# A change to a kernel

A Trainium2 kernel in Tile for eight cores. Each change is traced through the code before it is run; then its result is given, and at the end why.

## The inputs

The reference program's inputs, by name, type and shape, before any split over the cores:

~~~text
x: bfloat16 [16, 128, 32, 32]
L0_conv_w_qkv: bfloat16 [1536, 128]
L0_conv_b_qkv: bfloat16 [1536]
L0_conv_w_out: bfloat16 [128, 512]
L0_conv_b_out: bfloat16 [128]
L1_conv_w1: bfloat16 [128, 128, 3, 3]
L1_conv_w2: bfloat16 [128, 128, 3, 3]
L1_conv_gamma1: bfloat16 [128]
L1_conv_beta1: bfloat16 [128]
L1_conv_gamma2: bfloat16 [128]
L1_conv_beta2: bfloat16 [128]
~~~

## The kernel

This version passes the check below.

~~~python
import concourse.bass as bass
import concourse.tile as tile
from concourse import mybir
from concourse.masks import make_identity
F32 = mybir.dt.float32
BF = mybir.dt.bfloat16
ALU = mybir.AluOpType
AF = mybir.ActivationFunctionType
AX = mybir.AxisListType
GROUPS = [list(range(8))]
MAGIC = 12582912.0
def input_shard_spec():
    return {"x": (("core_a", "core_b", "hbm"), None, None, None)}
def kernel(tc, ins, outs):
    nc = tc.nc
    x, out = ins["x"], outs[0]
    wqkv, bqkv = ins["L0_conv_w_qkv"], ins["L0_conv_b_qkv"]
    wout, bout = ins["L0_conv_w_out"], ins["L0_conv_b_out"]
    NH, C, N, MT = 4, 128, 1024, 8
    SC = 128 ** -0.5
    with tc.sbuf_pool(name="const", bufs=1) as cp, tc.sbuf_pool(name="work", bufs=2) as wp, \
         tc.sbuf_pool(name="pp", bufs=3) as ppool:
        xb = cp.tile([128, 2, N], BF, name="xb")
        wq = cp.tile([128, 12, 128], BF, name="wq")
        wo = cp.tile([128, 512], BF, name="wo")
        bq = cp.tile([12, 128], BF, name="bq")
        wc = [cp.tile([128, 1152], BF, name=f"wc{i}") for i in range(2)]
        ident = cp.tile([128, 128], BF, name="ident")
        vec = cp.tile([128, 5], BF, name="vec")
        w_r = wqkv.rearrange("(j p) c -> p j c", p=128)
        nc.sync.dma_start(out=wq[:, 0:3], in_=w_r[:, 0:3])
        nc.scalar.dma_start(out=xb[:, 0], in_=x[0].rearrange("c h w -> c (h w)"))
        nc.sync.dma_start(out=bq[:], in_=bqkv.rearrange("(j p) -> j p", p=128))
        nc.sync.dma_start(out=wo[:], in_=wout[:, :])
        nc.sync.dma_start(out=wq[:, 3:12], in_=w_r[:, 3:12])
        nc.sync.dma_start(out=xb[:, 1], in_=x[1].rearrange("c h w -> c (h w)"))
        for i, k in enumerate(("L1_conv_w1", "L1_conv_w2")):
            nc.sync.dma_start(out=wc[i][:], in_=ins[k].rearrange("o i h w -> o (i h w)"))
        for i, k in enumerate(("L0_conv_b_out", "L1_conv_gamma1", "L1_conv_beta1", "L1_conv_gamma2", "L1_conv_beta2")):
            nc.gpsimd.dma_start(out=vec[:, i:i + 1], in_=ins[k].rearrange("(p o) -> p o", o=1))
        make_identity(nc, ident[:])
        apad = [cp.tile([128, 34, 34], BF, name=f"apad{i}") for i in range(2)]
        bpad = [cp.tile([128, 34, 34], BF, name=f"bpad{i}") for i in range(2)]
        for t in apad + bpad:
            nc.gpsimd.memset(t[:], 128.0)
        vwa = cp.tile([128, 2, MT, NH, 129], BF, name="vwa")
        nc.gpsimd.memset(vwa[:, :, :, :, 128:129], 1.0)
        x1f = cp.tile([128, 2, N], F32, name="x1f")
        x1b = cp.tile([128, 2, N], BF, name="x1b")
        with tc.psum_pool(name="ps_s", bufs=2) as pss, tc.psum_pool(name="ps_u", bufs=1) as psu, \
             tc.psum_pool(name="ps_m", bufs=1) as psm:
            A = cp.tile([128, NH, 128], BF, name="A")
            WV = cp.tile([128, NH * 128], BF, name="WV")
            woT = cp.tile([128, NH, 128], BF, name="woT")
            bT = cp.tile([128, 12], BF, name="bT")
            tb = cp.tile([128, NH], F32, name="tb")
            yc = cp.tile([128, 1], F32, name="yc")
            pm = psm.tile([128, 512], BF, name="pm_b", tag="m")
            nc.tensor.transpose(pm[:, 0:12], bq[:], ident[0:12, 0:12])
            nc.vector.tensor_copy(out=bT[:], in_=pm[:, 0:12])
            pm = psm.tile([128, 512], F32, name="pm_a", tag="m")
            for h in range(NH):
                nc.tensor.matmul(pm[:, h * 128:(h + 1) * 128], wq[:, 3 * h], wq[:, 3 * h + 1], start=True, stop=True)
            nc.vector.tensor_copy(out=A[:], in_=pm[:].rearrange("p (h c) -> p h c", h=NH))
            pm = psm.tile([128, 512], F32, name="pm_tb", tag="m")
            for h in range(NH):
                nc.tensor.matmul(pm[:, h:h + 1], wq[:, 3 * h + 1], bT[:, 3 * h:3 * h + 1], start=True, stop=True)
            nc.vector.tensor_copy(out=tb[:], in_=pm[:, 0:NH])
            pm = psm.tile([128, 512], BF, name="pm_w", tag="m")
            wov = wo[:].rearrange("o (d h) -> o d h", h=NH)
            for h in range(NH):
                nc.tensor.transpose(pm[:, h * 128:(h + 1) * 128], wov[:, :, h], ident[:])
            nc.vector.tensor_copy(out=woT[:], in_=pm[:].rearrange("p (h c) -> p h c", h=NH))
            pm = psm.tile([128, 512], F32, name="pm_wv", tag="m")
            for h in range(NH):
                nc.tensor.matmul(pm[:, h * 128:(h + 1) * 128], wq[:, 3 * h + 2], woT[:, h], start=True, stop=True)
            nc.vector.tensor_copy(out=WV[:], in_=pm[:])
            pm = psm.tile([128, 512], F32, name="pm_y", tag="m")
            for h in range(NH):
                nc.tensor.matmul(pm[:, 0:1], woT[:, h], bT[:, 3 * h + 2:3 * h + 3], start=(h == 0), stop=(h == NH - 1))
            nc.vector.tensor_tensor(out=yc[:], in0=pm[:, 0:1], in1=vec[:, 0:1], op=ALU.add)
            for b in range(2):
                for mt in range(MT):
                    pm = psm.tile([128, 512], F32, name="pm_vw", tag="m")
                    nc.tensor.matmul(pm[:], xb[:, b, mt * 128:(mt + 1) * 128], WV[:], start=True, stop=True)
                    nc.vector.tensor_copy(out=vwa[:, b, mt, :, 0:128], in_=pm[:].rearrange("p (h c) -> p h c", h=NH))
                acc = wp.tile([128, MT, 128], F32, name="acc")
                accb = wp.tile([128, MT, 128], BF, name="accb")
                for h in range(NH):
                    t = wp.tile([128, N], BF, name="t")
                    for j in range(2):
                        pm = psm.tile([128, 512], F32, name="pm_t", tag="m")
                        nc.tensor.matmul(pm[:], A[:, h], xb[:, b, j * 512:(j + 1) * 512], start=True, stop=True)
                        nc.vector.tensor_scalar(out=t[:, j * 512:(j + 1) * 512], in0=pm[:], scalar1=tb[:, h:h + 1], scalar2=None, op0=ALU.add)
                    us = [psu.tile([128, 3, 129], F32, name=f"u{g}") for g in range(3)]
                    for mt in range(MT):
                        s = pss.tile([128, N], F32, name="s")
                        for j in range(2):
                            nc.tensor.matmul(s[:, j * 512:(j + 1) * 512], xb[:, b, mt * 128:(mt + 1) * 128], t[:, j * 512:(j + 1) * 512], start=True, stop=True)
                        p = ppool.tile([128, N], BF, name="p")
                        nc.scalar.activation(out=p[:], in_=s[:], func=AF.Exp, scale=SC)
                        for nt in range(MT):
                            nc.tensor.matmul(us[nt // 3][:, nt % 3], p[:, nt * 128:(nt + 1) * 128], vwa[:, b, mt, h], start=(mt == 0 and nt % 3 == 0), stop=(mt == MT - 1), skip_group_check=True)
                    rc = wp.tile([128, MT], F32, name="rc")
                    for nt in range(MT):
                        u = us[nt // 3]
                        nc.vector.reciprocal(out=rc[:, nt:nt + 1], in_=u[:, nt % 3, 128:129])
                        if h == 0:
                            nc.vector.tensor_scalar(out=acc[:, nt], in0=u[:, nt % 3, 0:128], scalar1=rc[:, nt:nt + 1], scalar2=None, op0=ALU.mult)
                        else:
                            dst = accb if h == NH - 1 else acc
                            nc.vector.scalar_tensor_tensor(out=dst[:, nt], in0=u[:, nt % 3, 0:128], scalar=rc[:, nt:nt + 1], in1=acc[:, nt], op0=ALU.mult, op1=ALU.add)
                for j in range(2):
                    pm = psm.tile([128, 512], BF, name="pm_tr", tag="m")
                    for k in range(4):
                        nc.tensor.transpose(pm[:, k * 128:(k + 1) * 128], accb[:, j * 4 + k], ident[:])
                    nc.vector.scalar_tensor_tensor(out=x1f[:, b, j * 512:(j + 1) * 512], in0=pm[:], scalar=yc[:], in1=xb[:, b, j * 512:(j + 1) * 512], op0=ALU.add, op1=ALU.add)
                    q = wp.tile([128, 512], BF, name="q")
                    nc.vector.tensor_scalar(out=q[:], in0=x1f[:, b, j * 512:(j + 1) * 512], scalar1=15.0, scalar2=128.0, op0=ALU.mult, op1=ALU.add)
                    nc.vector.tensor_scalar(out=apad[b][:, 1 + j * 16:17 + j * 16, 1:33], in0=q[:].rearrange("p (a c) -> p a c", c=32), scalar1=128.0, scalar2=143.0, op0=ALU.max, op1=ALU.min)
                nc.gpsimd.tensor_copy(out=x1b[:, b], in_=x1f[:, b])
        wT = [cp.tile([128, 9, 128], BF, name=f"wT{i}") for i in range(2)]
        al = []
        from concourse import bass_isa
        with tc.psum_pool(name="ps_w", bufs=1) as psw, tc.psum_pool(name="ps_c", bufs=1) as psc:
            for i in range(2):
                mx = cp.tile([128, 1], F32, name=f"mx{i}")
                nc.vector.tensor_reduce(out=mx[:], in_=wc[i][:], axis=AX.X, op=ALU.max, apply_absolute_value=True)
                a_ = cp.tile([128, 1], F32, name=f"al{i}")
                nc.gpsimd.partition_all_reduce(a_[:], mx[:], 128, bass_isa.ReduceOp.max)
                nc.vector.tensor_scalar(out=a_[:], in0=a_[:], scalar1=1e-12, scalar2=None, op0=ALU.add)
                al.append(a_)
                wf = wp.tile([128, 1152], F32, name="wf")
                rb = cp.tile([128, 1], BF, name=f"rb{i}")
                rr = cp.tile([128, 5], F32, name=f"rr{i}")
                r, rh, rl, e1, e2 = (rr[:, q:q + 1] for q in range(5))
                nc.vector.reciprocal(out=r, in_=a_[:])
                nc.vector.tensor_copy(out=rb[:], in_=r)
                nc.vector.tensor_copy(out=rh, in_=rb[:])
                nc.vector.tensor_tensor(out=rl, in0=r, in1=rh, op=ALU.subtract)
                nc.vector.tensor_scalar(out=e1, in0=rh, scalar1=a_[:], scalar2=1.0, op0=ALU.mult, op1=ALU.subtract)
                nc.vector.scalar_tensor_tensor(out=e2, in0=rl, scalar=a_[:], in1=e1, op0=ALU.mult, op1=ALU.add)
                nc.vector.tensor_scalar(out=e2, in0=e2, scalar1=r, scalar2=None, op0=ALU.mult)
                nc.vector.tensor_tensor(out=rl, in0=rl, in1=e2, op=ALU.subtract)
                nc.vector.tensor_scalar(out=wf[:], in0=wc[i][:], scalar1=rl, scalar2=None, op0=ALU.mult)
                nc.vector.scalar_tensor_tensor(out=wf[:], in0=wc[i][:], scalar=rh, in1=wf[:], op0=ALU.mult, op1=ALU.add)
                nc.vector.tensor_scalar(out=wf[:], in0=wf[:], scalar1=1.0, scalar2=-1.0, op0=ALU.min, op1=ALU.max)
                wqt = wp.tile([128, 9, 128], BF, name="wqt")
                nc.vector.tensor_scalar(out=wf[:], in0=wf[:], scalar1=7.0, scalar2=MAGIC, op0=ALU.mult, op1=ALU.add)
                nc.vector.tensor_scalar(out=wqt[:], in0=wf[:].rearrange("p (c t) -> p t c", t=9), scalar1=MAGIC, scalar2=None, op0=ALU.subtract)
                pw = psw.tile([128, 9, 128], BF, name="pw")
                for k in range(9):
                    nc.tensor.transpose(pw[:, k], wqt[:, k], ident[:])
                nc.vector.tensor_copy(out=wT[i][:], in_=pw[:])
            def conv(src, w, nm):
                st = cp.tile([128, 4, 6], F32, name=f"st_{nm}")
                accs = []
                for b in range(2):
                    for j in range(2):
                        ps = psc.tile([128, 512], F32, name=f"c{b}{j}")
                        for k in range(9):
                            dy, dx = divmod(k, 3)
                            nc.tensor.matmul(ps[:], w[:, k], src[b][:, j * 16 + dy:j * 16 + dy + 16, dx:dx + 32], start=(k == 0), stop=(k == 8))
                        nc.vector.bn_stats(out=st[:, 2 * b + j], in_=ps[:])
                        accs.append(ps)
                ag = cp.tile([128, 8, 24], F32, name=f"ag_{nm}")
                with tc.collective(replica_groups=GROUPS, shared_outs=[ag[:]], sems=1) as cc:
                    (recv,) = cc.sems
                    cc.remote_dma_broadcast_einops(ag[:], st[:].rearrange("p a b -> p (a b)"), remote_sem=recv, repeat="R p f -> S p R f")
                    cc.wait_inc(recv, 16, acquire=[ag[:]])
                mv = cp.tile([128, 2], F32, name=f"mv_{nm}")
                nc.vector.bn_aggr(out=mv[:], in_=ag[:].rearrange("p a b -> p (a b)"))
                return accs, mv
            def affine(mv, i, mul, add, nm):
                gm, bt = vec[:, 1 + 2 * i:2 + 2 * i], vec[:, 2 + 2 * i:3 + 2 * i]
                s = cp.tile([128, 8], F32, name=f"aff_{nm}")
                sc, sc2, r, k, b2 = (s[:, q:q + 1] for q in range(5))
                nc.vector.tensor_scalar(out=sc, in0=al[i][:], scalar1=1.0 / 105.0, scalar2=None, op0=ALU.mult)
                nc.vector.tensor_tensor(out=sc2, in0=sc, in1=sc, op=ALU.mult)
                nc.vector.tensor_scalar(out=b2, in0=bt, scalar1=mul, scalar2=add, op0=ALU.mult, op1=ALU.add)
                nc.vector.scalar_tensor_tensor(out=sc, in0=sc, scalar=mul, in1=gm, op0=ALU.mult, op1=ALU.mult)
                nc.vector.tensor_scalar(out=r, in0=mv[:, 1:2], scalar1=sc2, scalar2=1e-5, op0=ALU.mult, op1=ALU.add)
                nc.scalar.activation(out=r, in_=r, func=AF.Sqrt)
                nc.vector.reciprocal(out=r, in_=r)
                nc.vector.tensor_tensor(out=r, in0=r, in1=sc, op=ALU.mult)
                nc.vector.scalar_tensor_tensor(out=k, in0=mv[:, 0:1], scalar=r, in1=b2, op0=ALU.mult, op1=ALU.subtract)
                nc.vector.tensor_scalar(out=k, in0=k, scalar1=-1.0, scalar2=None, op0=ALU.mult)
                return r, k
            accs, mv = conv(apad, wT[0], "1")
            r, k = affine(mv, 0, 15.0, 128.0, "1")
            for b in range(2):
                for j in range(2):
                    q = wp.tile([128, 512], BF, name="q")
                    nc.scalar.activation(out=q[:], in_=accs[2 * b + j][:], func=AF.Identity, scale=r, bias=k)
                    nc.vector.tensor_scalar(out=bpad[b][:, 1 + j * 16:17 + j * 16, 1:33], in0=q[:].rearrange("p (a c) -> p a c", c=32), scalar1=128.0, scalar2=143.0, op0=ALU.max, op1=ALU.min)
            accs, mv = conv(bpad, wT[1], "2")
            r, k = affine(mv, 1, 1.0, 0.0, "2")
            fin = cp.tile([128, 2, N], BF, name="fin")
            for b in range(2):
                for j in range(2):
                    tmp = wp.tile([128, 512], F32, name="tmp")
                    nc.scalar.activation(out=tmp[:], in_=accs[2 * b + j][:], func=AF.Identity, scale=r, bias=k)
                    nc.vector.tensor_tensor(out=fin[:, b, j * 512:(j + 1) * 512], in0=tmp[:], in1=x1f[:, b, j * 512:(j + 1) * 512], op=ALU.add)
            ev = cp.tile([128, 8, 2 * N], BF, name="ev")
            with tc.collective(replica_groups=GROUPS, shared_outs=[ev[:]], sems=1) as cc:
                (recv,) = cc.sems
                cc.remote_dma_broadcast_einops(ev[:], fin[:].rearrange("p a b -> p (a b)"), remote_sem=recv, repeat="R p f -> S p R f")
                cc.wait_inc(recv, 16, acquire=[ev[:]])
            for g in range(4):
                eng = nc.sync if g % 2 == 0 else nc.scalar
                eng.dma_start(out=out[g * 4:(g + 1) * 4].rearrange("b c h w -> c b (h w)"), in_=ev[:, g * 2:(g + 1) * 2].rearrange("p r (b f) -> p (r b) f", b=2))
~~~

## The check

Each version is built for the chip and then run in the instruction-level simulator with its race detector on. The run must end, and the outputs must be finite and agree with the reference within bounds. A version can fail by a data race, a semaphore race, a deadlock, NaN or inf, wrong values, a read of memory that it has not written, or a refusal by the build. The simulator fills memory that was never written with NaN and refuses most reads of bytes that still belong to an earlier tile. Tile gives a tile its slot at its first write; tiles of one tag take their slots in the order in which the code first writes them, while other ready work may be reordered; a deadlock over slots is found when the kernel is built. The race detector takes semaphore waits and drains, with what follows from them, as order. Queue order serves between TensorE's matmuls and transposes, except in the row-tile case below; on another engine it does not order a compute instruction's write after an earlier compute instruction's read, whatever the distance. It also counts as data races, when nothing orders them, two engines on one PSUM bank and 32-partition quadrant, reads included; two matmuls from different row tiles of one tiling mode into one bank and quadrant; and two Pool instructions in which different Q7 cores both read or both write the same 16 partitions, the cores being counted from each operand's start partition. A wait on an engine's compute instruction covers its earlier compute instructions. Most reads of SBUF or PSUM bytes last written under another tensor's name are refused, padding included.

## Change 1, to the kernel above

~~~diff
--- before.py
+++ after.py
@@ -7,205 +7,339 @@
 ALU = mybir.AluOpType
 AF = mybir.ActivationFunctionType
 AX = mybir.AxisListType
+ET = mybir.EngineType
 GROUPS = [list(range(8))]
 MAGIC = 12582912.0
+NH, C, N, MT = 4, 128, 1024, 8
+SC = 128 ** -0.5
+NG = [(0, 3), (3, 3), (6, 2)]
+DEPTH = 3
 def input_shard_spec():
     return {"x": (("core_a", "core_b", "hbm"), None, None, None)}
 def kernel(tc, ins, outs):
     nc = tc.nc
+    with tc.sbuf_pool(name="const", bufs=1) as cp, tc.sbuf_pool(name="work", bufs=2) as wp, \
+         tc.sbuf_pool(name="pp", bufs=6) as ppool, tc.psum_pool(name="ps_s", bufs=4) as pss, \
+         tc.psum_pool(name="ps_u", bufs=2) as psu, tc.psum_pool(name="ps_m", bufs=2) as psm:
+        every = [cp.tile([128, 8, 2 * N], BF, name=n) for n in ("x1all", "rawall")]
+        ags = [cp.tile([128, 8, 3], F32, name=f"ag{i}") for i in range(2)]
+        with tc.collective(replica_groups=GROUPS, shared_outs=[t[:] for t in every + ags], sems=8) as cc:
+            with tc.manual_schedule(engines={ET.PE, ET.Activation, ET.DVE, ET.SP}):
+                _body(tc, nc, ins, outs, cp, wp, ppool, pss, psu, psm, every, ags, cc)
+def _body(tc, nc, ins, outs, cp, wp, ppool, pss, psu, psm, every, ags, cc):
     x, out = ins["x"], outs[0]
-    wqkv, bqkv = ins["L0_conv_w_qkv"], ins["L0_conv_b_qkv"]
-    wout, bout = ins["L0_conv_w_out"], ins["L0_conv_b_out"]
-    NH, C, N, MT = 4, 128, 1024, 8
-    SC = 128 ** -0.5
-    with tc.sbuf_pool(name="const", bufs=1) as cp, tc.sbuf_pool(name="work", bufs=2) as wp, \
-         tc.sbuf_pool(name="pp", bufs=3) as ppool:
-        xb = cp.tile([128, 2, N], BF, name="xb")
-        wq = cp.tile([128, 12, 128], BF, name="wq")
-        wo = cp.tile([128, 512], BF, name="wo")
-        bq = cp.tile([12, 128], BF, name="bq")
-        wc = [cp.tile([128, 1152], BF, name=f"wc{i}") for i in range(2)]
-        ident = cp.tile([128, 128], BF, name="ident")
-        vec = cp.tile([128, 5], BF, name="vec")
-        w_r = wqkv.rearrange("(j p) c -> p j c", p=128)
-        nc.sync.dma_start(out=wq[:, 0:3], in_=w_r[:, 0:3])
-        nc.scalar.dma_start(out=xb[:, 0], in_=x[0].rearrange("c h w -> c (h w)"))
-        nc.sync.dma_start(out=bq[:], in_=bqkv.rearrange("(j p) -> j p", p=128))
-        nc.sync.dma_start(out=wo[:], in_=wout[:, :])
-        nc.sync.dma_start(out=wq[:, 3:12], in_=w_r[:, 3:12])
-        nc.sync.dma_start(out=xb[:, 1], in_=x[1].rearrange("c h w -> c (h w)"))
-        for i, k in enumerate(("L1_conv_w1", "L1_conv_w2")):
-            nc.sync.dma_start(out=wc[i][:], in_=ins[k].rearrange("o i h w -> o (i h w)"))
-        for i, k in enumerate(("L0_conv_b_out", "L1_conv_gamma1", "L1_conv_beta1", "L1_conv_gamma2", "L1_conv_beta2")):
-            nc.gpsimd.dma_start(out=vec[:, i:i + 1], in_=ins[k].rearrange("(p o) -> p o", o=1))
-        make_identity(nc, ident[:])
-        apad = [cp.tile([128, 34, 34], BF, name=f"apad{i}") for i in range(2)]
-        bpad = [cp.tile([128, 34, 34], BF, name=f"bpad{i}") for i in range(2)]
-        for t in apad + bpad:
-            nc.gpsimd.memset(t[:], 128.0)
-        vwa = cp.tile([128, 2, MT, NH, 129], BF, name="vwa")
-        nc.gpsimd.memset(vwa[:, :, :, :, 128:129], 1.0)
-        x1f = cp.tile([128, 2, N], F32, name="x1f")
-        x1b = cp.tile([128, 2, N], BF, name="x1b")
-        with tc.psum_pool(name="ps_s", bufs=2) as pss, tc.psum_pool(name="ps_u", bufs=1) as psu, \
-             tc.psum_pool(name="ps_m", bufs=1) as psm:
-            A = cp.tile([128, NH, 128], BF, name="A")
-            WV = cp.tile([128, NH * 128], BF, name="WV")
-            woT = cp.tile([128, NH, 128], BF, name="woT")
-            bT = cp.tile([128, 12], BF, name="bT")
-            tb = cp.tile([128, NH], F32, name="tb")
-            yc = cp.tile([128, 1], F32, name="yc")
-            pm = psm.tile([128, 512], BF, name="pm_b", tag="m")
-            nc.tensor.transpose(pm[:, 0:12], bq[:], ident[0:12, 0:12])
-            nc.vector.tensor_copy(out=bT[:], in_=pm[:, 0:12])
-            pm = psm.tile([128, 512], F32, name="pm_a", tag="m")
-            for h in range(NH):
-                nc.tensor.matmul(pm[:, h * 128:(h + 1) * 128], wq[:, 3 * h], wq[:, 3 * h + 1], start=True, stop=True)
-            nc.vector.tensor_copy(out=A[:], in_=pm[:].rearrange("p (h c) -> p h c", h=NH))
-            pm = psm.tile([128, 512], F32, name="pm_tb", tag="m")
-            for h in range(NH):
-                nc.tensor.matmul(pm[:, h:h + 1], wq[:, 3 * h + 1], bT[:, 3 * h:3 * h + 1], start=True, stop=True)
-            nc.vector.tensor_copy(out=tb[:], in_=pm[:, 0:NH])
-            pm = psm.tile([128, 512], BF, name="pm_w", tag="m")
-            wov = wo[:].rearrange("o (d h) -> o d h", h=NH)
-            for h in range(NH):
-                nc.tensor.transpose(pm[:, h * 128:(h + 1) * 128], wov[:, :, h], ident[:])
-            nc.vector.tensor_copy(out=woT[:], in_=pm[:].rearrange("p (h c) -> p h c", h=NH))
-            pm = psm.tile([128, 512], F32, name="pm_wv", tag="m")
-            for h in range(NH):
-                nc.tensor.matmul(pm[:, h * 128:(h + 1) * 128], wq[:, 3 * h + 2], woT[:, h], start=True, stop=True)
-            nc.vector.tensor_copy(out=WV[:], in_=pm[:])
-            pm = psm.tile([128, 512], F32, name="pm_y", tag="m")
-            for h in range(NH):
-                nc.tensor.matmul(pm[:, 0:1], woT[:, h], bT[:, 3 * h + 2:3 * h + 3], start=(h == 0), stop=(h == NH - 1))
-            nc.vector.tensor_tensor(out=yc[:], in0=pm[:, 0:1], in1=vec[:, 0:1], op=ALU.add)
-            for b in range(2):
-                for mt in range(MT):
-                    pm = psm.tile([128, 512], F32, name="pm_vw", tag="m")
-                    nc.tensor.matmul(pm[:], xb[:, b, mt * 128:(mt + 1) * 128], WV[:], start=True, stop=True)
-                    nc.vector.tensor_copy(out=vwa[:, b, mt, :, 0:128], in_=pm[:].rearrange("p (h c) -> p h c", h=NH))
-                acc = wp.tile([128, MT, 128], F32, name="acc")
-                accb = wp.tile([128, MT, 128], BF, name="accb")
-                for h in range(NH):
-                    t = wp.tile([128, N], BF, name="t")
-                    for j in range(2):
-                        pm = psm.tile([128, 512], F32, name="pm_t", tag="m")
-                        nc.tensor.matmul(pm[:], A[:, h], xb[:, b, j * 512:(j + 1) * 512], start=True, stop=True)
-                        nc.vector.tensor_scalar(out=t[:, j * 512:(j + 1) * 512], in0=pm[:], scalar1=tb[:, h:h + 1], scalar2=None, op0=ALU.add)
-                    us = [psu.tile([128, 3, 129], F32, name=f"u{g}") for g in range(3)]
-                    for mt in range(MT):
-                        s = pss.tile([128, N], F32, name="s")
-                        for j in range(2):
-                            nc.tensor.matmul(s[:, j * 512:(j + 1) * 512], xb[:, b, mt * 128:(mt + 1) * 128], t[:, j * 512:(j + 1) * 512], start=True, stop=True)
-                        p = ppool.tile([128, N], BF, name="p")
-                        nc.scalar.activation(out=p[:], in_=s[:], func=AF.Exp, scale=SC)
-                        for nt in range(MT):
-                            nc.tensor.matmul(us[nt // 3][:, nt % 3], p[:, nt * 128:(nt + 1) * 128], vwa[:, b, mt, h], start=(mt == 0 and nt % 3 == 0), stop=(mt == MT - 1), skip_group_check=True)
-                    rc = wp.tile([128, MT], F32, name="rc")
-                    for nt in range(MT):
-                        u = us[nt // 3]
-                        nc.vector.reciprocal(out=rc[:, nt:nt + 1], in_=u[:, nt % 3, 128:129])
-                        if h == 0:
-                            nc.vector.tensor_scalar(out=acc[:, nt], in0=u[:, nt % 3, 0:128], scalar1=rc[:, nt:nt + 1], scalar2=None, op0=ALU.mult)
-                        else:
-                            dst = accb if h == NH - 1 else acc
-                            nc.vector.scalar_tensor_tensor(out=dst[:, nt], in0=u[:, nt % 3, 0:128], scalar=rc[:, nt:nt + 1], in1=acc[:, nt], op0=ALU.mult, op1=ALU.add)
-                for j in range(2):
-                    pm = psm.tile([128, 512], BF, name="pm_tr", tag="m")
-                    for k in range(4):
-                        nc.tensor.transpose(pm[:, k * 128:(k + 1) * 128], accb[:, j * 4 + k], ident[:])
-                    nc.vector.scalar_tensor_tensor(out=x1f[:, b, j * 512:(j + 1) * 512], in0=pm[:], scalar=yc[:], in1=xb[:, b, j * 512:(j + 1) * 512], op0=ALU.add, op1=ALU.add)
-                    q = wp.tile([128, 512], BF, name="q")
-                    nc.vector.tensor_scalar(out=q[:], in0=x1f[:, b, j * 512:(j + 1) * 512], scalar1=15.0, scalar2=128.0, op0=ALU.mult, op1=ALU.add)
-                    nc.vector.tensor_scalar(out=apad[b][:, 1 + j * 16:17 + j * 16, 1:33], in0=q[:].rearrange("p (a c) -> p a c", c=32), scalar1=128.0, scalar2=143.0, op0=ALU.max, op1=ALU.min)
-                nc.gpsimd.tensor_copy(out=x1b[:, b], in_=x1f[:, b])
-        wT = [cp.tile([128, 9, 128], BF, name=f"wT{i}") for i in range(2)]
-        al = []
-        from concourse import bass_isa
-        with tc.psum_pool(name="ps_w", bufs=1) as psw, tc.psum_pool(name="ps_c", bufs=1) as psc:
-            for i in range(2):
-                mx = cp.tile([128, 1], F32, name=f"mx{i}")
-                nc.vector.tensor_reduce(out=mx[:], in_=wc[i][:], axis=AX.X, op=ALU.max, apply_absolute_value=True)
-                a_ = cp.tile([128, 1], F32, name=f"al{i}")
-                nc.gpsimd.partition_all_reduce(a_[:], mx[:], 128, bass_isa.ReduceOp.max)
-                nc.vector.tensor_scalar(out=a_[:], in0=a_[:], scalar1=1e-12, scalar2=None, op0=ALU.add)
-                al.append(a_)
-                wf = wp.tile([128, 1152], F32, name="wf")
-                rb = cp.tile([128, 1], BF, name=f"rb{i}")
-                rr = cp.tile([128, 5], F32, name=f"rr{i}")
-                r, rh, rl, e1, e2 = (rr[:, q:q + 1] for q in range(5))
-                nc.vector.reciprocal(out=r, in_=a_[:])
-                nc.vector.tensor_copy(out=rb[:], in_=r)
-                nc.vector.tensor_copy(out=rh, in_=rb[:])
-                nc.vector.tensor_tensor(out=rl, in0=r, in1=rh, op=ALU.subtract)
-                nc.vector.tensor_scalar(out=e1, in0=rh, scalar1=a_[:], scalar2=1.0, op0=ALU.mult, op1=ALU.subtract)
-                nc.vector.scalar_tensor_tensor(out=e2, in0=rl, scalar=a_[:], in1=e1, op0=ALU.mult, op1=ALU.add)
-                nc.vector.tensor_scalar(out=e2, in0=e2, scalar1=r, scalar2=None, op0=ALU.mult)
-                nc.vector.tensor_tensor(out=rl, in0=rl, in1=e2, op=ALU.subtract)
-                nc.vector.tensor_scalar(out=wf[:], in0=wc[i][:], scalar1=rl, scalar2=None, op0=ALU.mult)
-                nc.vector.scalar_tensor_tensor(out=wf[:], in0=wc[i][:], scalar=rh, in1=wf[:], op0=ALU.mult, op1=ALU.add)
-                nc.vector.tensor_scalar(out=wf[:], in0=wf[:], scalar1=1.0, scalar2=-1.0, op0=ALU.min, op1=ALU.max)
-                wqt = wp.tile([128, 9, 128], BF, name="wqt")
-                nc.vector.tensor_scalar(out=wf[:], in0=wf[:], scalar1=7.0, scalar2=MAGIC, op0=ALU.mult, op1=ALU.add)
-                nc.vector.tensor_scalar(out=wqt[:], in0=wf[:].rearrange("p (c t) -> p t c", t=9), scalar1=MAGIC, scalar2=None, op0=ALU.subtract)
-                pw = psw.tile([128, 9, 128], BF, name="pw")
-                for k in range(9):
-                    nc.tensor.transpose(pw[:, k], wqt[:, k], ident[:])
-                nc.vector.tensor_copy(out=wT[i][:], in_=pw[:])
-            def conv(src, w, nm):
-                st = cp.tile([128, 4, 6], F32, name=f"st_{nm}")
-                accs = []
-                for b in range(2):
-                    for j in range(2):
-                        ps = psc.tile([128, 512], F32, name=f"c{b}{j}")
-                        for k in range(9):
-                            dy, dx = divmod(k, 3)
-                            nc.tensor.matmul(ps[:], w[:, k], src[b][:, j * 16 + dy:j * 16 + dy + 16, dx:dx + 32], start=(k == 0), stop=(k == 8))
-                        nc.vector.bn_stats(out=st[:, 2 * b + j], in_=ps[:])
-                        accs.append(ps)
-                ag = cp.tile([128, 8, 24], F32, name=f"ag_{nm}")
-                with tc.collective(replica_groups=GROUPS, shared_outs=[ag[:]], sems=1) as cc:
-                    (recv,) = cc.sems
-                    cc.remote_dma_broadcast_einops(ag[:], st[:].rearrange("p a b -> p (a b)"), remote_sem=recv, repeat="R p f -> S p R f")
-                    cc.wait_inc(recv, 16, acquire=[ag[:]])
-                mv = cp.tile([128, 2], F32, name=f"mv_{nm}")
-                nc.vector.bn_aggr(out=mv[:], in_=ag[:].rearrange("p a b -> p (a b)"))
-                return accs, mv
-            def affine(mv, i, mul, add, nm):
-                gm, bt = vec[:, 1 + 2 * i:2 + 2 * i], vec[:, 2 + 2 * i:3 + 2 * i]
-                s = cp.tile([128, 8], F32, name=f"aff_{nm}")
-                sc, sc2, r, k, b2 = (s[:, q:q + 1] for q in range(5))
-                nc.vector.tensor_scalar(out=sc, in0=al[i][:], scalar1=1.0 / 105.0, scalar2=None, op0=ALU.mult)
-                nc.vector.tensor_tensor(out=sc2, in0=sc, in1=sc, op=ALU.mult)
-                nc.vector.tensor_scalar(out=b2, in0=bt, scalar1=mul, scalar2=add, op0=ALU.mult, op1=ALU.add)
-                nc.vector.scalar_tensor_tensor(out=sc, in0=sc, scalar=mul, in1=gm, op0=ALU.mult, op1=ALU.mult)
-                nc.vector.tensor_scalar(out=r, in0=mv[:, 1:2], scalar1=sc2, scalar2=1e-5, op0=ALU.mult, op1=ALU.add)
-                nc.scalar.activation(out=r, in_=r, func=AF.Sqrt)
-                nc.vector.reciprocal(out=r, in_=r)
-                nc.vector.tensor_tensor(out=r, in0=r, in1=sc, op=ALU.mult)
-                nc.vector.scalar_tensor_tensor(out=k, in0=mv[:, 0:1], scalar=r, in1=b2, op0=ALU.mult, op1=ALU.subtract)
-                nc.vector.tensor_scalar(out=k, in0=k, scalar1=-1.0, scalar2=None, op0=ALU.mult)
-                return r, k
-            accs, mv = conv(apad, wT[0], "1")
-            r, k = affine(mv, 0, 15.0, 128.0, "1")
-            for b in range(2):
-                for j in range(2):
-                    q = wp.tile([128, 512], BF, name="q")
-                    nc.scalar.activation(out=q[:], in_=accs[2 * b + j][:], func=AF.Identity, scale=r, bias=k)
-                    nc.vector.tensor_scalar(out=bpad[b][:, 1 + j * 16:17 + j * 16, 1:33], in0=q[:].rearrange("p (a c) -> p a c", c=32), scalar1=128.0, scalar2=143.0, op0=ALU.max, op1=ALU.min)
-            accs, mv = conv(bpad, wT[1], "2")
-            r, k = affine(mv, 1, 1.0, 0.0, "2")
-            fin = cp.tile([128, 2, N], BF, name="fin")
-            for b in range(2):
-                for j in range(2):
-                    tmp = wp.tile([128, 512], F32, name="tmp")
-                    nc.scalar.activation(out=tmp[:], in_=accs[2 * b + j][:], func=AF.Identity, scale=r, bias=k)
-                    nc.vector.tensor_tensor(out=fin[:, b, j * 512:(j + 1) * 512], in0=tmp[:], in1=x1f[:, b, j * 512:(j + 1) * 512], op=ALU.add)
-            ev = cp.tile([128, 8, 2 * N], BF, name="ev")
-            with tc.collective(replica_groups=GROUPS, shared_outs=[ev[:]], sems=1) as cc:
-                (recv,) = cc.sems
-                cc.remote_dma_broadcast_einops(ev[:], fin[:].rearrange("p a b -> p (a b)"), remote_sem=recv, repeat="R p f -> S p R f")
-                cc.wait_inc(recv, 16, acquire=[ev[:]])
-            for g in range(4):
-                eng = nc.sync if g % 2 == 0 else nc.scalar
-                eng.dma_start(out=out[g * 4:(g + 1) * 4].rearrange("b c h w -> c b (h w)"), in_=ev[:, g * 2:(g + 1) * 2].rearrange("p r (b f) -> p (r b) f", b=2))
+    x1all, rawall = every
+    V, S, P, T = nc.vector, nc.scalar, nc.gpsimd, nc.tensor
+    xb = cp.tile([128, 2, N], BF, name="xb")
+    wq = cp.tile([128, 12, 128], BF, name="wq")
+    wo = cp.tile([128, 512], BF, name="wo")
+    bq = cp.tile([12, 128], BF, name="bq")
+    wc = [cp.tile([128, 1152], BF, name=f"wc{i}") for i in range(2)]
+    ident = cp.tile([128, 128], BF, name="ident")
+    vec = cp.tile([128, 5], BF, name="vec")
+    make_identity(nc, ident[:])
+    w_r = ins["L0_conv_w_qkv"].rearrange("(j p) c -> p j c", p=128)
+    xr = x.rearrange("b c h w -> b c (h w)")
+    nc.sync.dma_start(out=wq[:, 0:3], in_=w_r[:, 0:3])
+    S.dma_start(out=xb[:, 0, 0:512], in_=xr[0][:, 0:512])
+    nc.sync.dma_start(out=bq[:], in_=ins["L0_conv_b_qkv"].rearrange("(j p) -> j p", p=128))
+    S.dma_start(out=xb[:, 0, 512:1024], in_=xr[0][:, 512:1024])
+    nc.sync.dma_start(out=wo[:], in_=ins["L0_conv_w_out"][:, :])
+    nc.sync.dma_start(out=wq[:, 3:12], in_=w_r[:, 3:12])
+    nc.sync.dma_start(out=xb[:, 1], in_=xr[1])
+    for i, k in enumerate(("L1_conv_w1", "L1_conv_w2")):
+        nc.sync.dma_start(out=wc[i][:], in_=ins[k].rearrange("o i h w -> o (i h w)"))
+    for i, k in enumerate(("L0_conv_b_out", "L1_conv_gamma1", "L1_conv_beta1", "L1_conv_gamma2", "L1_conv_beta2")):
+        nc.sync.dma_start(out=vec[:, i:i + 1], in_=ins[k].rearrange("(p o) -> p o", o=1))
+    vwa = cp.tile([128, 2, NH, MT, 129], BF, name="vwa")
+    P.memset(vwa[:, :, :, :, 128:129], 1.0)
+    apad = [cp.tile([128, 34, 34], BF, name=f"apad{i}") for i in range(2)]
+    bpad = [cp.tile([128, 34, 34], BF, name=f"bpad{i}") for i in range(2)]
+    for t_ in apad + bpad:
+        P.memset(t_[:], 128.0)
+    ones1 = cp.tile([1, 128], BF, name="ones1")
+    P.memset(ones1[:], 1.0)
+    st3 = [cp.tile([128, 3], F32, name=f"st3_{i}") for i in range(2)]
+    epst = cp.tile([128, 1], F32, name="epst")
+    c128 = cp.tile([128, 1], F32, name="c128")
+    P.memset(st3[0][:], 1.0)
+    P.memset(st3[1][:], 1.0)
+    P.memset(epst[:], 1e-5)
+    P.memset(c128[:], 128.0)
+    x1f = cp.tile([128, 2, N], F32, name="x1f")
+    x1b = cp.tile([128, 2, N], BF, name="x1b")
+    raw = cp.tile([128, 2, N], BF, name="raw")
+    A = cp.tile([128, NH, 128], BF, name="A")
+    WV = cp.tile([128, NH, 128], BF, name="WV")
+    woT = cp.tile([128, NH, 128], BF, name="woT")
+    bT = cp.tile([128, 12], BF, name="bT")
+    tb = cp.tile([128, NH], F32, name="tb")
+    yc = cp.tile([128, 1], F32, name="yc")
+    tall = cp.tile([128, 2, NH, N], BF, name="tall")
+    wov = wo[:].rearrange("o (d h) -> o d h", h=NH)
+    def pm_tile(dt=F32):
+        return psm.tile([128, 512], dt, name="pm", tag="m", padded_shape=None) if False else psm.tile([128, 512], dt, name="pm" + ("b" if dt == BF else "f"), tag="m")
+    def w_A(hs):
+        pm = pm_tile()
+        for i, h in enumerate(hs):
+            T.matmul(pm[:, i * 128:(i + 1) * 128], wq[:, 3 * h], wq[:, 3 * h + 1], start=True, stop=True)
+        V.tensor_copy(out=A[:, hs[0]:hs[-1] + 1], in_=pm[:, 0:128 * len(hs)].rearrange("p (h c) -> p h c", c=128))
+    def w_b():
+        pm = pm_tile(BF)
+        T.transpose(pm[:, 0:12], bq[:], ident[0:12, 0:12])
+        V.tensor_copy(out=bT[:], in_=pm[:, 0:12])
+    def w_tb(hs):
+        pm = pm_tile()
+        for h in hs:
+            T.matmul(pm[:, h:h + 1], wq[:, 3 * h + 1], bT[:, 3 * h:3 * h + 1], start=True, stop=True)
+        V.tensor_copy(out=tb[:, hs[0]:hs[-1] + 1], in_=pm[:, hs[0]:hs[-1] + 1])
+    def w_woT():
+        pm = pm_tile(BF)
+        for h in range(NH):
+            T.transpose(pm[:, h * 128:(h + 1) * 128], wov[:, :, h], ident[:])
+        V.tensor_copy(out=woT[:], in_=pm[:].rearrange("p (h c) -> p h c", h=NH))
+    def w_WV(hs):
+        pm = pm_tile()
+        for i, h in enumerate(hs):
+            T.matmul(pm[:, i * 128:(i + 1) * 128], wq[:, 3 * h + 2], woT[:, h], start=True, stop=True)
+        V.tensor_copy(out=WV[:, hs[0]:hs[-1] + 1], in_=pm[:, 0:128 * len(hs)].rearrange("p (h c) -> p h c", c=128))
+    def w_yc():
+        pm = pm_tile()
+        for h in range(NH):
+            T.matmul(pm[:, 0:1], woT[:, h], bT[:, 3 * h + 2:3 * h + 3], start=(h == 0), stop=(h == NH - 1))
+        V.tensor_tensor(out=yc[:], in0=pm[:, 0:1], in1=vec[:, 0:1], op=ALU.add)
+    def p_t(b, h, j):
+        pm = pm_tile()
+        sl = slice(j * 512, (j + 1) * 512)
+        T.matmul(pm[:], A[:, h], xb[:, b, sl], start=True, stop=True)
+        V.tensor_scalar(out=tall[:, b, h, sl], in0=pm[:], scalar1=tb[:, h:h + 1], scalar2=None, op0=ALU.add)
+    def p_vw(b, h, q):
+        pm = pm_tile()
+        for k in range(4):
+            mt = q * 4 + k
+            T.matmul(pm[:, k * 128:(k + 1) * 128], xb[:, b, mt * 128:(mt + 1) * 128], WV[:, h], start=True, stop=True)
+        V.tensor_copy(out=vwa[:, b, h, q * 4:q * 4 + 4, 0:128], in_=pm[:].rearrange("p (m c) -> p m c", c=128))
+    wT = [cp.tile([128, 9, 128], BF, name=f"wT{i}") for i in range(2)]
+    al = cp.tile([128, 2], F32, name="al")
+    offn = cp.tile([128, 1], F32, name="offn")
+    wf = [wp.tile([128, 1152], F32, name=f"wf{i}") for i in range(2)]
+    wqt = [wp.tile([128, 9, 128], BF, name=f"wqt{i}") for i in range(2)]
+    rr = [cp.tile([128, 5], F32, name=f"rr{i}") for i in range(2)]
+    def c_max():
+        mx = cp.tile([128, 2], BF, name="mx")
+        for i in range(2):
+            V.tensor_reduce(out=mx[:, i:i + 1], in_=wc[i][:], axis=AX.X, op=ALU.max, apply_absolute_value=True)
+        pm = pm_tile(BF)
+        for i in range(2):
+            T.transpose(pm[0:1, i * 128:(i + 1) * 128], mx[:, i:i + 1], ident[:])
+        am = cp.tile([1, 2], BF, name="am")
+        V.tensor_reduce(out=am[:], in_=pm[0:1, 0:256].rearrange("p (a b) -> p a b", a=2), axis=AX.X, op=ALU.max)
+        pm = pm_tile()
+        T.matmul(pm[:, 0:2], ones1[:], am[:], start=True, stop=True)
+        V.tensor_scalar(out=al[:], in0=pm[:, 0:2], scalar1=1e-12, scalar2=None, op0=ALU.add)
+    def c_q1(i):
+        a_ = al[:, i:i + 1]
+        rb = cp.tile([128, 1], BF, name=f"rb{i}")
+        r, rh, rl, e1, e2 = (rr[i][:, q:q + 1] for q in range(5))
+        V.reciprocal(out=r, in_=a_)
+        V.tensor_copy(out=rb[:], in_=r)
+        V.tensor_copy(out=rh, in_=rb[:])
+        V.tensor_tensor(out=rl, in0=r, in1=rh, op=ALU.subtract)
+        V.tensor_scalar(out=e1, in0=rh, scalar1=a_, scalar2=1.0, op0=ALU.mult, op1=ALU.subtract)
+        V.scalar_tensor_tensor(out=e2, in0=rl, scalar=a_, in1=e1, op0=ALU.mult, op1=ALU.add)
+        V.tensor_scalar(out=e2, in0=e2, scalar1=r, scalar2=None, op0=ALU.mult)
+        V.tensor_tensor(out=rl, in0=rl, in1=e2, op=ALU.subtract)
+    def c_q2(i):
+        V.tensor_scalar(out=wf[i][:], in0=wc[i][:], scalar1=rr[i][:, 2:3], scalar2=None, op0=ALU.mult)
+    def c_q3(i):
+        V.scalar_tensor_tensor(out=wf[i][:], in0=wc[i][:], scalar=rr[i][:, 1:2], in1=wf[i][:], op0=ALU.mult, op1=ALU.add)
+    def c_q4(i):
+        V.tensor_scalar(out=wf[i][:], in0=wf[i][:], scalar1=1.0, scalar2=-1.0, op0=ALU.min, op1=ALU.max)
+        V.tensor_scalar(out=wf[i][:], in0=wf[i][:], scalar1=7.0, scalar2=MAGIC, op0=ALU.mult, op1=ALU.add)
+    def c_q5(i):
+        V.tensor_scalar(out=wqt[i][:], in0=wf[i][:].rearrange("p (c t) -> p t c", t=9), scalar1=MAGIC, scalar2=None, op0=ALU.subtract)
+    def c_tr(i, ks):
+        pm = pm_tile(BF)
+        for n_, k in enumerate(ks):
+            T.transpose(pm[:, n_ * 128:(n_ + 1) * 128], wqt[i][:, k], ident[:])
+        V.tensor_copy(out=wT[i][:, ks[0]:ks[-1] + 1], in_=pm[:, 0:128 * len(ks)].rearrange("p (k c) -> p k c", c=128))
+    G = [cp.tile([128, 1], F32, name=f"G{i}") for i in range(2)]
+    sc2 = [cp.tile([128, 1], F32, name=f"sc2_{i}") for i in range(2)]
+    b2 = [cp.tile([128, 1], F32, name=f"b2_{i}") for i in range(2)]
+    def c_vec():
+        V.tensor_reduce(out=offn[:], in_=wqt[1][:], axis=AX.XY, op=ALU.add)
+        V.tensor_scalar(out=offn[:], in0=offn[:], scalar1=-128.0, scalar2=None, op0=ALU.mult)
+        for i, (mul, add) in enumerate(((15.0, 128.0), (1.0, 0.0))):
+            gm, bt = vec[:, 1 + 2 * i:2 + 2 * i], vec[:, 2 + 2 * i:3 + 2 * i]
+            s_ = cp.tile([128, 1], F32, name=f"s_{i}")
+            V.tensor_scalar(out=s_[:], in0=al[:, i:i + 1], scalar1=1.0 / 105.0, scalar2=None, op0=ALU.mult)
+            V.tensor_tensor(out=sc2[i][:], in0=s_[:], in1=s_[:], op=ALU.mult)
+            V.tensor_scalar(out=b2[i][:], in0=bt, scalar1=mul, scalar2=add, op0=ALU.mult, op1=ALU.add)
+            V.scalar_tensor_tensor(out=G[i][:], in0=s_[:], scalar=mul, in1=gm, op0=ALU.mult, op1=ALU.mult)
+    units = [(b, g, h) for b in range(2) for g in range(3) for h in range(NH)]
+    accs, us, ps = {}, {}, {}
+    def s_step(i):
+        (b, g, h), mt = units[i // MT], i % MT
+        n0, gn = NG[g]
+        w = gn * 128
+        s = pss.tile([128, 512], F32, name="s")
+        T.matmul(s[:, 0:w], xb[:, b, mt * 128:(mt + 1) * 128], tall[:, b, h, n0 * 128:n0 * 128 + w], start=True, stop=True)
+        p = ppool.tile([128, 384], BF, name="p")
+        S.activation(out=p[:, 0:w], in_=s[:, 0:w], func=AF.Exp, scale=SC)
+        ps[i] = p
+    def u_step(i):
+        (b, g, h), mt = units[i // MT], i % MT
+        n0, gn = NG[g]
+        if mt == 0:
+            us[i // MT] = psu.tile([128, 3, 129], F32, name="u")
+        u, p = us[i // MT], ps.pop(i)
+        for k in range(gn):
+            T.matmul(u[:, k], p[:, k * 128:(k + 1) * 128], vwa[:, b, h, mt], start=(mt == 0 and k == 0), stop=(mt == MT - 1), skip_group_check=True)
+        if mt == MT - 1:
+            drain(i // MT)
+    def drain(ui):
+        b, g, h = units[ui]
+        n0, gn = NG[g]
+        u = us.pop(ui)
+        if h == 0:
+            accs[b, g] = (wp.tile([128, 3, 128], F32, name="acc"), wp.tile([128, 3, 128], BF, name="accb"))
+        acc, accb = accs[b, g]
+        rc = wp.tile([128, 3], F32, name="rc")
+        V.reciprocal(out=rc[:, 0:gn], in_=u[:, 0:gn, 128])
+        for k in range(gn):
+            if h == 0:
+                V.tensor_scalar(out=acc[:, k], in0=u[:, k, 0:128], scalar1=rc[:, k:k + 1], scalar2=None, op0=ALU.mult)
+            else:
+                dst = accb if h == NH - 1 else acc
+                V.scalar_tensor_tensor(out=dst[:, k], in0=u[:, k, 0:128], scalar=rc[:, k:k + 1], in1=acc[:, k], op0=ALU.mult, op1=ALU.add)
+    def fin_group(b, g):
+        n0, gn = NG[g]
+        w = gn * 128
+        sl = slice(n0 * 128, n0 * 128 + w)
+        r0 = n0 * 4
+        accb = accs[b, g][1]
+        pm = pm_tile(BF)
+        for k in range(gn):
+            T.transpose(pm[:, k * 128:(k + 1) * 128], accb[:, k], ident[:])
+        V.scalar_tensor_tensor(out=x1f[:, b, sl], in0=pm[:, 0:w], scalar=yc[:], in1=xb[:, b, sl], op0=ALU.add, op1=ALU.add)
+        q = wp.tile([128, 384], BF, name="q")
+        S.activation(out=q[:, 0:w], in_=x1f[:, b, sl], func=AF.Identity, scale=15.0, bias=c128[:])
+        V.tensor_scalar(out=apad[b][:, 1 + r0:1 + r0 + 4 * gn, 1:33], in0=q[:, 0:w].rearrange("p (a c) -> p a c", c=32), scalar1=128.0, scalar2=143.0, op0=ALU.max, op1=ALU.min)
+        P.tensor_copy(out=x1b[:, b, sl], in_=x1f[:, b, sl])
+    def send(dst, src, i):
+        cc.remote_dma_broadcast_einops(dst, src, remote_sem=cc.sems[i], repeat="R p f -> S p R f")
+    w_b()
+    w_A([0])
+    w_tb([0])
+    p_t(0, 0, 0)
+    w_woT()
+    w_WV([0])
+    fill = {}
+    def at(u, *fs):
+        fill.setdefault(u, []).extend(fs)
+    at(0, lambda: p_vw(0, 0, 0), lambda: p_vw(0, 0, 1), lambda: p_t(0, 0, 1), lambda: w_A([1, 2, 3]), lambda: w_tb([1, 2, 3]), lambda: p_t(0, 1, 0), lambda: w_WV([1, 2, 3]),
+       lambda: p_vw(0, 1, 0))
+    at(1, lambda: p_vw(0, 1, 1), lambda: p_t(0, 1, 1), w_yc, lambda: p_t(0, 2, 0), lambda: p_vw(0, 2, 0), lambda: p_vw(0, 2, 1), lambda: p_t(0, 2, 1))
+    at(2, lambda: p_t(0, 3, 0), lambda: p_vw(0, 3, 0), lambda: p_vw(0, 3, 1), lambda: p_t(0, 3, 1))
+    at(4, c_max)
+    at(5, lambda: c_q1(0), lambda: c_q1(1))
+    at(6, lambda: c_q2(0), lambda: c_q3(0), lambda: c_q4(0))
+    at(7, lambda: c_q5(0), lambda: c_q2(1), lambda: c_q3(1))
+    for h in range(NH):
+        at(8 + h, *[(lambda h=h, j=j: p_t(1, h, j)) for j in range(2)], *[(lambda h=h, j=j: p_vw(1, h, j)) for j in range(2)])
+    at(13, lambda: c_q4(1), lambda: c_q5(1))
+    at(14, lambda: c_tr(0, [0, 1, 2, 3]), lambda: c_tr(0, [4, 5, 6, 7]), lambda: c_tr(0, [8]))
+    at(15, lambda: c_tr(1, [0, 1, 2, 3]), lambda: c_tr(1, [4, 5, 6, 7]), lambda: c_tr(1, [8]))
+    at(17, c_vec)
+    late = {}
+    for b in range(2):
+        for g in range(3):
+            if (b, g) != (1, 2):
+                late[b * 12 + g * 4 + 4] = (b, g)
+    at(13, lambda: send(x1all[:, :, 0:N], x1b[:, 0], 0))
+    total = len(units) * MT
+    for i in range(total + DEPTH):
+        if i < total:
+            s_step(i)
+        fs = fill.get(i // MT, [])
+        if fs and not (i % MT == 0 and i >= MT):
+            fs.pop(0)()
+        if i >= DEPTH:
+            u_step(i - DEPTH)
+        if i % MT == 4 and i // MT in late:
+            fin_group(*late[i // MT])
+    assert not any(fill.values())
+    CH = [(0, 0, 16), (0, 16, 16), (1, 0, 16), (1, 16, 8), (1, 24, 8)]
+    def conv_chunk(src, w, ps_, b, r0, nr, st):
+        o0 = (r0 % 16) * 32
+        for k in range(9):
+            dy, dx = divmod(k, 3)
+            T.matmul(ps_[:, o0:o0 + nr * 32], w[:, k], src[b][:, r0 + dy:r0 + dy + nr, dx:dx + 32], start=(k == 0), stop=(k == 8), skip_group_check=True)
+        V.bn_stats(out=st, in_=ps_[:, o0:o0 + nr * 32])
+    def stats(st, i, sem):
+        V.bn_aggr(out=st3[i][:, 1:3], in_=st[:].rearrange("p a b -> p (a b)"))
+        send(ags[i][:], st3[i][:], sem)
+        cc.wait_inc(cc.sems[sem], 16, acquire=[ags[i][:]])
+        mv = cp.tile([128, 2], F32, name=f"mv{i}")
+        sd = cp.tile([128, 3], F32, name=f"sd{i}")
+        V.bn_aggr(out=mv[:], in_=ags[i][:].rearrange("p a b -> p (a b)"))
+        S.activation(out=sd[:, 0:1], in_=mv[:, 1:2], func=AF.Sqrt, scale=sc2[i][:], bias=epst[:])
+        V.reciprocal(out=sd[:, 0:1], in_=sd[:, 0:1])
+        r, nk = sd[:, 1:2], sd[:, 2:3]
+        V.tensor_scalar(out=r, in0=sd[:, 0:1], scalar1=G[i][:], scalar2=None, op0=ALU.mult)
+        return mv, r, nk
+    c1 = []
+    st = cp.tile([128, 5, 6], F32, name="stc1")
+    for n_, (b, r0, nr) in enumerate(CH):
+        if r0 % 16 == 0:
+            c1.append(pss.tile([128, 512], F32, name="s"))
+        conv_chunk(apad, wT[0], c1[-1], b, r0, nr, st[:, n_])
+        if n_ == 0:
+            fin_group(1, 2)
+            warm = cp.tile([128, 1], F32, name="warm")
+            S.activation(out=warm[:], in_=epst[:], func=AF.Sqrt)
+    mv, r, nk = stats(st, 0, 1)
+    kk = cp.tile([128, 1], F32, name="kk")
+    V.scalar_tensor_tensor(out=nk, in0=mv[:, 0:1], scalar=r, in1=b2[0][:], op0=ALU.mult, op1=ALU.subtract)
+    V.tensor_scalar(out=kk[:], in0=nk, scalar1=-1.0, scalar2=None, op0=ALU.mult)
+    for n_ in range(4):
+        b, r0 = n_ // 2, (n_ % 2) * 16
+        q = wp.tile([128, 512], BF, name="q2")
+        if n_ % 2 == 0:
+            V.tensor_scalar(out=q[:], in0=c1[n_][:], scalar1=r, scalar2=nk, op0=ALU.mult, op1=ALU.subtract)
+        else:
+            S.activation(out=q[:], in_=c1[n_][:], func=AF.Identity, scale=r, bias=kk[:])
+        V.tensor_scalar(out=bpad[b][:, 1 + r0:17 + r0, 1:33], in0=q[:].rearrange("p (a c) -> p a c", c=32), scalar1=128.0, scalar2=143.0, op0=ALU.max, op1=ALU.min)
+    send(x1all[:, :, N:2 * N], x1b[:, 1], 2)
+    c2 = []
+    st = cp.tile([128, 5, 6], F32, name="stc2")
+    for n_, (b, r0, nr) in enumerate(CH):
+        if r0 % 16 == 0:
+            c2.append(psm.tile([128, 512], F32, name="pmf", tag="m") if b == 0 else psu.tile([128, 512], F32, name="uc", tag="u"))
+        conv_chunk(bpad, wT[1], c2[-1], b, r0, nr, st[:, n_])
+        o0 = r0 * 32
+        S.activation(out=raw[:, b, o0:o0 + nr * 32], in_=c2[-1][:, (r0 % 16) * 32:(r0 % 16 + nr) * 32], func=AF.Identity, bias=offn[:])
+        if n_ == 1:
+            send(rawall[:, :, 0:N], raw[:, 0], 3)
+    mv, r, nk = stats(st, 1, 4)
+    send(rawall[:, :, N:2 * N], raw[:, 1], 5)
+    k2 = cp.tile([128, 2], F32, name="k2")
+    V.tensor_scalar(out=k2[:, 0:1], in0=mv[:, 0:1], scalar1=offn[:], scalar2=r, op0=ALU.add, op1=ALU.mult)
+    V.tensor_tensor(out=k2[:, 1:2], in0=b2[1][:], in1=k2[:, 0:1], op=ALU.subtract)
+    k = k2[:, 1:2]
+    cc.wait_inc(cc.sems[0], 16, acquire=[x1all[:, :, 0:N]])
+    cc.wait_inc(cc.sems[2], 16, acquire=[x1all[:, :, N:2 * N]])
+    cc.wait_inc(cc.sems[3], 16, acquire=[rawall[:, :, 0:N]])
+    cc.wait_inc(cc.sems[5], 16, acquire=[rawall[:, :, N:2 * N]])
+    outr = out.rearrange("(r b) c h w -> b r c (h w)", b=2)
+    for b in range(2):
+        for rk in range(8):
+            sl = slice(b * N, (b + 1) * N)
+            tmp = wp.tile([128, N], BF, name="tmp")
+            fo = ppool.tile([128, N], BF, name="fo")
+            if rk % 4 == 0:
+                V.tensor_scalar(out=tmp[:], in0=rawall[:, rk, sl], scalar1=r, scalar2=k, op0=ALU.mult, op1=ALU.add)
+            else:
+                S.activation(out=tmp[:], in_=rawall[:, rk, sl], func=AF.Identity, scale=r, bias=k)
+            V.tensor_tensor(out=fo[:], in0=tmp[:], in1=x1all[:, rk, sl], op=ALU.add)
+            nc.sync.dma_start(out=outr[b, rk], in_=fo[:])
~~~

### Trace

1. Hunks, in order.
- Header: constants move to module level; `NG`, `DEPTH`, `ET` are new.
- Pools: `ps_s` bufs 4, `ps_u` 2, `ps_m` 2, `pp` 6. One collective with `sems=8` spans the body; shared tiles are `x1all`, `rawall`, two `ags`. `manual_schedule` fixes PE, ACT, DVE and SP.
- Loads: `xb[:, 0]` comes in two halves, `vec` moves to SP, `vwa` becomes `[128, 2, NH, MT, 129]`.
- Weight preparation becomes functions on tag `m`; the conv maximum goes through PE.
- Attention becomes 24 units of 8 steps with a `fill` table.
- Conv: five chunks, three-word statistics.
- Tail: x1 and raw conv output are broadcast and combined on every core.

2. PSUM space. Tag `s` is 2048 bytes, 4 banks. Tag `u` is 3*129*4 = 1548, padded to a bank, 2 banks; `uc` carries `tag="u"`, the name of the other tile. Tag `m` has 2 banks. The total is 8 of 8. In `pm_tile` the `if False` branch never runs, so `padded_shape` is never passed.

3. SBUF space. Const: two 32768 tiles, `vwa` 16512, `tall` 16384, pads 9248, `x1f` 8192, `xb`, `x1b`, `raw` 12288, `wq` 3072, `wc` 4608, `wT` 4608, `A`, `WV`, `woT`, `wo` 4096, `ident` and `bq` 512: about 145000. Work: `wf` 18432, `wqt` 9216, `acc` 3072, `accb` 1536, `q` 1536, `q2` 2048, `tmp` 4096: about 39900. `pp`: 4608 + 12288. That gives about 201900 plus one or two KiB of small tiles. The Trainium skill's SBUF page leaves about 208 KiB, 212992 bytes. There is room.

4. Does a fill function run before its consumer in program order? Unit 0 pops at i = 0..7, eight entries for eight pops; later units pop at seven steps, because `i % MT == 0` is skipped. Unit 1 has seven entries.
- `u_step(0)` comes at i=3 and reads `vwa[:, 0, 0, 0]`; `p_vw(0,0,0)` popped at 0 and `p_vw(0,0,1)` at 1. The latter covers mt 4, read at i=7.
- Unit 1 scores start at i=8 and read `tall[:, 0, 1, 0:384]`. `w_A` pops at 3, `w_tb` at 4, `p_t(0,1,0)` at 5. `w_WV` pops at 6, `p_vw(0,1,0)` at 7, `p_vw(0,1,1)` at 9; the first use is at i=11 and mt 4 at i=15.
- Unit 2 starts at 16; `p_t(0,2,0)` pops at 12 and both `p_vw` by 14. Unit 3 starts at 24; its four pop at 17..20.
- Unit 4 reads columns 384..767, so both halves: `p_t(0,0,1)` popped at 2, the other heads by 20.
- Batch 1 is filled in units 8..11 and read from unit 12.
Every consumer follows its writer, and no list outlives its unit.

5. Do in-order engines deadlock on slots? Each `pm` is allocated, written by PE and read by DVE in one function, so a third `m` tile waits only on earlier instructions. `s` of step i waits for the Exp of i-4. `p` of step i waits for `u_step(i-6)`, emitted at i-3. A new `u` waits for the drain two units earlier. Group (0,0) drains at i=34, and `fin_group` runs at i=36; the next `acc` is written at about i=42. The final group drains at i=194, inside `total + DEPTH`. Conv 1 takes four `s` slots after every Exp is queued; conv 2 takes two `m` and two `u`, after `fin_group(1, 2)` and the last drain. No cycle appears.

6. Written bits. In `u_step`, start is set only at mt=0, k=0; it clears the bank, so k=1 and 2 overwrite and later steps add. For gn=2 only two columns are written, and the drain reads `0:gn`. Conv chunks (1,16,8) and (1,24,8) share a bank: the second start clears bits while the first group is complete with its data kept, as the PSUM page says of `first_mm`. No matmul returns to the first half. That holds.

7. Do two engines meet in one bank? `bn_stats` on DVE, the `raw` activation on ACT, and the next chunk on PE touch one tile; Tile serialises same-bank pairs of engines within a tensor. Different live tiles have their own banks. The K=1 matmul of `c_max` and K=12 transpose occupy slots that are handed on only after a DVE read, so no row-tile pair is left to queue order.

8. `c_max` operands. `mx` is bf16 of bf16 maxima, exact. Each transpose writes `pm[0:1, 128 columns]`, an even run. DVE reads one partition, giving `am` `[1, 2]`; `ones1` as stationary with K=1 copies it exactly to 128 partitions. `ones1` is set by the Pool memset. Maxima do not accumulate, and the `offn` sum is F32. Legal and equal to the all-reduce.

9. Statistics. `st3` is (1.0, mean, var). Does `bn_aggr` read a triple as count, mean, count times variance? With count 1 both possible meanings of the third word coincide, and all cores hold 2048 elements, so equal weights are right. Local chunks of 512 and 256 carry their own counts. The 1.0 comes from a Pool memset of the whole tile, before `st3[i][:, 1:3]` is written.

10. Affine algebra. Layer 1: `r = G / sqrt(var*sc2 + eps)`, `nk = mean*r - b2`; DVE computes `x*r - nk`, ACT uses `kk = -nk`. Same value as before. Layer 2: padding and interior both carry 128, so the offset is 128 times the sum of weights and `offn` removes it exactly before the bf16 rounding. `k = b2 - (mean + offn)*r` matches raw. The new roundings are bf16 on raw, tmp and x1, each about 0.2–0.4 percent; the outputs were bf16 already. The bounds are not printed, but this is a small loss.

11. Rows. Blocks of 128 pixels are 4 rows: group 2 writes rows 25..32 of `apad[1]`. Chunk (0,0,16) precedes `fin_group(1,2)` and reads only `apad[0]`; the chunks of batch 1 follow. `raw` offsets for (1,24,8): 768, from bank columns 256..511. Right.

12. Semaphores. Indices 0..5 each take one broadcast and one wait for 16, the passing count per broadcast. Sources: `x1b[:, 0]` is complete at i=100, sent at i=107; `x1b[:, 1]` after `fin_group(1,2)`; `raw[:, 0]` after chunk 1. All four bulk waits precede the first read of `x1all` or `rawall`. Which engine carries `wait_inc` and how Pool is ordered is not shown; in code order each wait follows its own send, and no send depends on a later wait.

13. Tail. `outr[b, rk]` is batch row 2*rk+b, the earlier layout. `fo` has six slots, freed by its DMA.

14. Weighing: no fault was met. The riskiest new access is the read of `rawall` and `x1all` filled by split broadcasts under one long collective; the four `cc.wait_inc(..., acquire=...)` lines close it. What remains is builder behaviour and bf16 tolerance. The forecast is that it passes.

Verdict before the run: it passes the check (chance of passing: 75 in 100).

### Result

The version passed the check.

## Why change 1 passed

A near version produced NaN or inf:

~~~text
concourse.bass_interp.WorkerFailure: Worker process crashed during simulation: 1 (exit code 1), 2 (exit code 1), 3 (exit code 1), 4 (exit code 1), 5 (exit code 1), 6 (exit code 1), 7 (exit code 1), 8 (exit code 1)
Worker 1 raised bass_rust.NonfiniteError: pmb_569 has 49152 nan elements, 100%
(The other workers' errors are in this exception's `raised`, and on stderr.)
~~~

From that version to this one:

~~~diff
--- before.py
+++ after.py
@@ -252,8 +252,9 @@
     at(15, lambda: c_tr(1, [0, 1, 2, 3]), lambda: c_tr(1, [4, 5, 6, 7]), lambda: c_tr(1, [8]))
     at(17, c_vec)
+    late = {}
     for b in range(2):
         for g in range(3):
             if (b, g) != (1, 2):
-                at(b * 12 + g * 4 + 4, lambda b=b, g=g: fin_group(b, g))
+                late[b * 12 + g * 4 + 4] = (b, g)
     at(13, lambda: send(x1all[:, :, 0:N], x1b[:, 0], 0))
     total = len(units) * MT
@@ -266,4 +267,6 @@
         if i >= DEPTH:
             u_step(i - DEPTH)
+        if i % MT == 4 and i // MT in late:
+            fin_group(*late[i // MT])
     assert not any(fill.values())
     CH = [(0, 0, 16), (0, 16, 16), (1, 0, 16), (1, 16, 8), (1, 24, 8)]
~~~

The fragile place is when `fin_group` is emitted relative to the drain that writes `accb`. Tile takes a read's dependencies from the accesses coded before it, so the transposes read whatever earlier code has written.

`drain(3)`, head 3 of group (0,0), is called from `u_step(31)` at i=34. The new line `if i % MT == 4 and i // MT in late:` calls `fin_group(0, 0)` at i=36, and it stands after `u_step` in the loop body. The other groups in `late` keep the same two-trip distance, for example drain at 98 and call at 100 for (0,2).

The near version queued `fin_group` in `fill`. Unit 4's list then holds `c_max`, popped at i=33, and `fin_group(0, 0)`, popped at i=34 before that trip's `u_step(31)`. Only head 3 writes `accb` (`dst = accb if h == NH - 1 else acc`), so the transposes read a tile nobody had written, which the simulator fills with NaN.

The message fits: 49152 is 128 × 384, a three-block group in a `pmb` tile, all NaN. It does not name the group; (0,0) is likely, being first. Units 12, 16 and 20 would also have popped theirs one trip early (not run).

The deciding rule is code order, read from the loop; the NaN fill comes from the check's text.

The trace in hindsight. Step 5 decided it: "Group (0,0) drains at i=34, and `fin_group` runs at i=36". Recounted, 31+3 is 34 and 4·8+4 is 36. Step 14 ranked the split broadcasts as riskiest, while the near version failed at the `accb` read that step 5 had closed.

Step 12 left `wait_inc` open. By default it executes nothing and holds no engine; this core's later accesses of the `acquire` buffers wait for the count. The pass settles the bf16 tolerance of step 10, and that the count-1 triple of step 9 serves, for this check, not for the chip.

To carry over. When a software-pipelined loop emits a consumer from a work list, compute the trip of the last producer, including the pipeline depth, and the trip and place in the body where the list pops the consumer.
